# A change to a kernel

A Trainium2 kernel in raw Bass. Each change is traced through the code before it is run; then its result is given, and at the end why.

## The inputs

The reference program's inputs, by name, type and shape:

~~~text
L0_attn_x: float32 [4, 1024, 1024]
L0_attn_wq_w: float32 [1024, 1024]
L0_attn_wq_b: float32 [1024]
L0_attn_wk_w: float32 [1024, 256]
L0_attn_wk_b: float32 [256]
L0_attn_wv_w: float32 [1024, 256]
L0_attn_wv_b: float32 [256]
L0_attn_wo_w: float32 [1024, 1024]
L0_attn_wo_b: float32 [1024]
L0_ffn_router_w: float32 [4, 1024]
L0_ffn_A: float32 [4, 16, 1024]
L0_ffn_B: float32 [4, 1024, 16]
L0_c: float32 [4, 1024]
L0_wmod: float32 [1024, 6144]
~~~

## The kernel

This version passes the check below. Parts that the changes do not touch are left out, as marked.

~~~python
from contextlib import ExitStack
import concourse.bass as bass
from concourse import mybir
ALU = mybir.AluOpType
ACT = mybir.ActivationFunctionType
F32 = mybir.dt.float32
F32R = mybir.dt.float32r
BF16 = mybir.dt.bfloat16
AX_X = mybir.AxisListType.X
P = 128
EPS = 1e-5
GATE_FLOOR = 0.25
def is_int(i, value):
    return isinstance(i, int) and i == value
def adaln_block(nc, x, w_q, w_k, w_v, w_o, b_q, b_k, b_v, b_o, lora_in, lora_out, c_t, w_mod, ident_in, earlier_in, out):
    NTOK, D = x.shape
    NB = c_t.shape[2]
    S = NTOK // NB
    KT = D // P
    NKV = w_k.shape[1]
    HD = 32
    REP = D // NKV
    G = NKV // HD
# ... lines 24 to 29 left out
    NIT = NB * G
    q_hi_d = nc.dram_tensor("q_hi_d", (NIT, P, S), F32, kind="Internal").ap()
# ... lines 32 to 35 left out
    att_d = nc.dram_tensor("att_d", (NIT, P, S), F32, kind="Internal").ap()
# ... lines 37 to 48 left out
def project(nc, x, w_q, w_k, w_v, b_q, b_k, b_v, c_t, w_mod, ident_in, ident,
            q_hi_d, q_lo_d, k_hi_d, k_lo_d, v_d, mod_raw_d, mod_gate_d):
    NTOK, D = x.shape
    NB = c_t.shape[2]
    KT = D // P
    NKV = w_k.shape[1]
    KVT = NKV // P
    HD = 32
    G = NKV // HD
    NW = D + 2 * NKV
    BLK = 512
    HALF = 256
# ... lines 61 to 64 left out
    SLOTS = 4
# ... lines 66 to 93 left out
    with ExitStack() as ctx:
        def sb(name, shape, dt):
            return ctx.enter_context(nc.sbuf_tensor(name, shape, dt))
        def sem(name):
            return ctx.enter_context(nc.semaphore(name))
# ... lines 99 to 126 left out
        t_ps = ctx.enter_context(nc.psum_tensor("t_ps", [P, 2, 512], F32))
        o_ps = ctx.enter_context(nc.psum_tensor("o_ps", [P, OBANKS, 512], F32))
        m_ps = ctx.enter_context(nc.psum_tensor("m_ps", [P, 512], F32))
# ... lines 130 to 158 left out
        with nc.Block() as block:
# ... lines 160 to 235 left out
            def _(act):
# ... lines 237 to 239 left out
                def weights():
                    for ch in range(W_CHUNKS):
                        slot, kt = ch % SLOTS, ch // 2
# ... lines 243 to 247 left out
                def do(i, b, par, evs, vec):
                    for ev in evs:
                        if ev[0] == "stats":
                            half = i * 2 + (2 + ev[1])
                            act.wait_ge(stats_done, half + 1)
                            nc.scalar.activation(std[:, :], mv[:, :, 1], ACT.Sqrt, bias=eps[:, 0:1])\
                              .then_inc(std_done, 1)
                        elif ev[0] == "turn":
                            hf, kt = ev[1:]
                            tile = i * (2 * KT) + ((2 + hf) * KT + kt)
                            if kt == 0 and hf == 0 and not is_int(i, -1):
                                act.wait_ge(o_ready, i * NG)
                            act.wait_ge(h_ready, tile + 1)
                            nc.scalar.copy(h_hi[:, 1 - par, kt, hf * HALF:(hf + 1) * HALF], h_f[:, kt % 2, :])\
                              .then_inc(h_hi_done, 1)
                        elif ev[0] == "group" and ev[1] < QK:
                            g = ev[1]
                            act.wait_ge(o_taken, i * NG + (g + 1))
                            act.wait_ge(qk_out[g % 2], i * (32 * QK // 2) + 32 * (g // 2))
                            nc.scalar.copy(o_hi[:, g % 2, :], o_f[:, g % 2, :]).then_inc(o_hi_done, 1)
# ... lines 268 to 271 left out
            def _(pool):
                def weights():
                    for ch in range(W_CHUNKS):
                        slot, kt = ch % SLOTS, ch // 2
# ... lines 276 to 279 left out
                def do(i, b, par, evs, vec):
                    for ev in evs:
                        if ev[0] == "turn":
                            hf, kt = ev[1:]
                            tile = i * (2 * KT) + ((2 + hf) * KT + kt)
                            cols = slice(hf * HALF, (hf + 1) * HALF)
                            pool.wait_ge(h_hi_done, tile + 1)
                            nc.gpsimd.tensor_tensor(h_lo[:, 1 - par, kt, cols], h_f[:, kt % 2, :],
                                                    h_hi[:, 1 - par, kt, cols].bitcast(F32), ALU.subtract)\
                              .then_inc(h_lo_done, 1)
                        elif ev[0] == "group" and ev[1] < QK:
                            g = ev[1]
                            pool.wait_ge(o_hi_done, i * QK + (g + 1))
                            nc.gpsimd.tensor_tensor(o_lo[:, g % 2, :], o_f[:, g % 2, :],
                                                    o_hi[:, g % 2, :].bitcast(F32), ALU.subtract)\
                              .then_inc(o_lo_done, 1)
# ... lines 296 to 299 left out
            def _(dve):
                nc.vector.memset(eps[:, :], EPS)
                dve.wait_ge(c_exp, 1)
                nc.vector.tensor_scalar(cr[:, :, :], ce[:, :, :], 1.0, None, ALU.add).then_inc(c_step, 1)
                dve.wait_ge(c_step, 1)
                nc.vector.reciprocal(ce[:, :, :], cr[:, :, :]).then_inc(c_step, 1)
                dve.wait_ge(c_step, 2)
                nc.vector.tensor_tensor(cr[:, :, :], cs[:, :, :], ce[:, :, :], ALU.mult).then_inc(c_step, 1)
                dve.wait_ge(c_step, 3)
                nc.vector.tensor_copy(c_rep[:, :, :].rearrange("p k (b r) -> p k b r", b=NB),
                                      cr[:, :, :].unsqueeze(3).broadcast_to([P, KT, NB, 8])).then_inc(c_done, 1)
                def do(i, b, par, evs, vec):
                    for ev in evs:
                        if ev[0] == "stats":
                            half = i * 2 + (2 + ev[1])
                            dve.wait_ge(x_in, half * 16 + 16)
                            for t in range(HT):
                                for c in range(2):
                                    last = nc.vector.bn_stats(stats[:, t, c, :], xn[:, t, c * 512:(c + 1) * 512])
                            last.then_inc(ln_step, 1)
                            dve.wait_ge(ln_step, half * 2 + 1)
                            dve.sem_inc(waited, 1)
                            for t in range(HT):
                                last = nc.vector.bn_aggr(mv[:, t, :], stats[:, t, :, :].rearrange("p c s -> p (c s)"))
                            last.then_inc(stats_done, 1)
                        elif ev[0] == "norm":
                            half = i * 2 + (2 + ev[1])
                            dve.wait_ge(std_done, half + 1)
                            nc.vector.reciprocal(rstd[:, :], std[:, :]).then_inc(ln_step, 1)
                            dve.wait_ge(ln_step, half * 2 + 2)
                            for t in range(HT):
                                last = nc.vector.tensor_scalar(xn[:, t, :], xn[:, t, :], mv[:, t, 0:1],
                                                               rstd[:, t:t + 1], ALU.subtract, ALU.mult)
                            last.then_inc(xn_ready, 1)
                        elif ev[0] == "turn":
# ... lines 335 to 346 left out
                            at = b + par
                            nc.vector.tensor_scalar(h_f[:, kt % 2, :], t_ps[:, kt % 2, 0:HALF],
                                                    scale1[:, kt, bass.ds(at, 1)], shift[:, kt, bass.ds(at, 1)],
                                                    ALU.mult, ALU.add).then_inc(h_ready, 1)
                        elif ev[0] == "group":
                            g = ev[1]
                            dve.wait_ge(o_ready, i * NG + (g + 1))
                            bank = (par * NG + g) % OBANKS
                            if g < QK:
                                if not (is_int(i, 0) and g < 2):
                                    dve.wait_ge(o_lo_done, i * QK + (g - 1))
                                nc.vector.tensor_scalar(o_f[:, g % 2, :], o_ps[:, bank, :], bias_qk[:, g:g + 1],
                                                        None, ALU.add).then_inc(o_taken, 1)
                            else:
                                v = g - QK
                                dve.wait_ge(v_out[v % 2], i * (16 * VG // 2) + 16 * (v // 2))
                                nc.vector.tensor_tensor(v_f[:, v % 2, :], o_ps[:, bank, 0:NKV], bias_v[:, :],
                                                        ALU.add).then_inc(o_taken, 1)
                        elif ev == ("mod", 1):
# ... lines 366 to 373 left out
                            nc.vector.scalar_tensor_tensor(mmax[:, :], mrow[:, :], 0.0, mmax[:, :], ALU.is_ge, ALU.mult)
                            nc.vector.scalar_tensor_tensor(mmin[:, :], mrow[:, :], 0.0, mmin[:, :], ALU.is_lt, ALU.mult)\
                              .then_inc(row_step, 1)
                            dve.wait_ge(row_step, vec * 3 + 3)
                            nc.vector.tensor_tensor(mgate[:, :], mmax[:, :], mmin[:, :], ALU.add).then_inc(row_ready, 1)
# ... lines 379 to 381 left out
            def _(pe):
                pe.wait_ge(c_done, 1)
                for ch in range(MOD_CHUNKS):
                    pe.wait_ge(stage_in[ch % SLOTS], 16 * (ch // SLOTS + 1))
                    w = stage[:, ch % SLOTS, :].rearrange("p (k n) -> p k n", k=KT)
                    for kt in range(KT):
                        last = nc.tensor.matmul(m_ps[:, ch * NB:(ch + 1) * NB], w[:, kt, :], cr[:, kt, :],
                                                start=(kt == 0), stop=(kt == KT - 1))
                    last.then_inc(stage_used, 1)
                def do(i, b, par, evs, vec):
                    for ev in evs:
                        if ev[0] == "turn":
# ... lines 394 to 397 left out
                            if not (is_int(i, -1) and hf == 0 and kt < 2):
                                pe.wait_ge(h_ready, tile - 1)
                            for t in range(HT):
                                last = nc.tensor.transpose(t_ps[:, kt % 2, t * P:(t + 1) * P],
                                                           xn[:, t, kt * P:(kt + 1) * P], ident[:, :])
                            last.then_inc(turned, 1)
                        elif ev[0] == "group":
# ... lines 405 to 407 left out
                            if not (is_int(i, 0) and g < OBANKS):
                                pe.wait_ge(o_taken, i * NG + (g - OBANKS + 1))
                            bank = (par * NG + g) % OBANKS
                            for kt in range(KT):
                                for n, (h, w) in enumerate(((h_hi, w_hi), (h_hi, w_lo), (h_lo, w_hi))):
                                    begin, end = kt == 0 and n == 0, kt == KT - 1 and n == 2
                                    if g < QK:
                                        last = nc.tensor.matmul(o_ps[:, bank, :], w[:, kt, g * P:(g + 1) * P],
                                                                h[:, par, kt, :], start=begin, stop=end)
                                    else:
                                        v = g - QK
                                        last = nc.tensor.matmul(o_ps[:, bank, 0:NKV],
                                                                h[:, par, kt, v * P:(v + 1) * P],
                                                                w[:, kt, D + NKV:NW], start=begin, stop=end)
                            last.then_inc(o_ready, 1)
                        elif ev[0] == "mod":
                            part = ev[1]
                            if part == 0 and not (is_int(vec, 0)):
                                pe.wait_ge(row_ready, vec)
                            for s in range(SLOTS):
                                pe.wait_ge(stage_in[s], vec * 32 + (stage_base[s] + 16 * (part + 1)))
                                for j in range(4):
                                    last = nc.tensor.matmul(m_ps[32 * j:32 * j + 32, 0:HALF],
                                                            c_rep[:, part * SLOTS + s, :],
                                                            stage[:, s, j * HALF:(j + 1) * HALF],
                                                            start=(part == 0 and s == 0),
                                                            stop=(part == 1 and s == SLOTS - 1))
                                last.then_inc(stage_used, 1)
                stage_base = [16 * MOD_CHUNKS // SLOTS + sum(16 if ch % 2 == 0 else 32 for ch in range(W_CHUNKS)
                                                             if ch % SLOTS == s) for s in range(SLOTS)]
                do(-1, -1, 1, FIRST, None)
                pe.wait_ge(w_lo_done, W_CHUNKS)
                blocks(pe, do)
def attend(nc, w_o, ident, wo_hi, wo_lo, q_hi_d, q_lo_d, k_hi_d, k_lo_d, v_d, att_d):
    NIT, _, S = q_hi_d.shape
    HD = 32
    REP = P // HD
    KT = w_o.shape[0] // P
    D = w_o.shape[1]
# ... lines 447 to 479 stand in the diff
        def ps(name, shape):
# ... lines 481 to 498 stand in the diff
        a_sb = sb("a_sb", [P, 2, QW], F32)
        wo_st = sb("wo_st", [P, D], F32)
        st_ps = ps("st_ps", [P, 2, QW])
# ... lines 502 to 508 stand in the diff
        wo_lo_done = sem("wo_lo_done")
        consts = sem("consts")
        s_ready = sem("s_ready")
        max_done = sem("max_done")
        m_step = sem("m_step")
        m_made = sem("m_made")
        m_ready = sem("m_ready")
# ... lines 516 to 522 stand in the diff
        den_taken = sem("den_taken")
# ... lines 524 to 578 stand in the diff
                nc.gpsimd.memset(m_parts[:, :, :, :], 0.0)
                nc.gpsimd.tensor_copy(ident_b[:, :], ident[:, :]).then_inc(consts, 1)
                def split(n):
                    if not is_int(n, 0):
                        pool.wait_ge(wo_lo_done, n)
                    pool.dma_start(wo_st[:, :], w_o[bass.ds(n * P, P), :]).then_inc(wo_in, 16)
                    pool.wait_ge(wo_in, n * 16 + 16)
                    hi = wo_hi[:, bass.ds(n, 1), :].rearrange("p k n -> p (k n)")
                    lo = wo_lo[:, bass.ds(n, 1), :].rearrange("p k n -> p (k n)")
                    nc.gpsimd.tensor_copy(hi, wo_st[:, :]).then_inc(wo_hi_done, 1)
                    pool.wait_ge(wo_hi_done, n + 1)
                    nc.gpsimd.tensor_tensor(lo, wo_st[:, :], hi.bitcast(F32), ALU.subtract).then_inc(wo_lo_done, 1)
# ... lines 591 to 667 stand in the diff
                    dve.wait_ge(m_step, base + 3)
# ... lines 669 to 794 stand in the diff
    NB = mod_raw_d.shape[1]
    G = att_d.shape[0] // NB
    E = 4
    ER = lora_out.shape[0]
    R = ER // E
    LORA_SCALE = 4.0
    NT = NTOK // P
    TPB = NT // NB
    HW = 512
    XR = 8
    with ExitStack() as ctx:
        def sb(name, shape, dt):
            return ctx.enter_context(nc.sbuf_tensor(name, shape, dt))
        def ps(name, shape):
            return ctx.enter_context(nc.psum_tensor(name, shape, F32))
        def sem(name):
            return ctx.enter_context(nc.semaphore(name))
        ga = sb("ga", [P, NB, D], F32)
        up = sb("up", [ER, NB, D], F32)
# ... lines 814 to 821 left out
        ones = sb("ones2", [P, P], F32R)
# ... lines 823 to 842 left out
        total = sb("total", [P, 1], F32)
# ... lines 844 to 880 left out
        def slots(eng, do):
            for t in range(TPB):
                do(t, 0, t)
            with eng.Fori(1, NB) as b:
# ... lines 885 to 889 left out
        def tile_of(slot, b, t, lag):
            if isinstance(slot, int) and not 0 <= slot - lag < NT:
# ... lines 892 to 895 left out
        with nc.Block() as block:
            @block.sync
            def _(sp):
# ... lines 899 to 909 left out
                def do(slot, b, t):
                    now = tile_of(slot, b, t, 0)
                    if now:
                        T, b, t = now
                        u = t % 2
                        if not (is_int(T, 0) or is_int(T, 1)):
                            sp.wait_ge(a_lo_done, T - 1)
                        src = att_d.rearrange("i p s -> (i p) s")[bass.ds(b * (G * P), G * P), t * P:(t + 1) * P]
                        sp.dma_start(a_f[:, u, :, :], src.rearrange("(k p) s -> p k s", p=P)).then_inc(a_in[u], 16)
                        if not (isinstance(T, int) and T < 4):
                            sp.wait_ge(x1_ready, T - 3)
                        sp.dma_start(x_sb[:, t % 4, :], x[bass.ds(T * P, P), :]).then_inc(x_in[t % 4], 16)
                def both(slot, b, t):
                    do(slot, b, t)
                    old = tile_of(slot, b, t, LAG)
                    if old:
                        T, _, t = old
                        sp.wait_ge(y_ready, T * 2 + 2)
                        sp.dma_start(out[bass.ds(T * P, P), :], x1[:, t % XR, :]).then_inc(y_out[t % XR], 16)
# ... lines 929 to 933 left out
                def do(slot, b, t):
                    now = tile_of(slot, b, t, 0)
                    if now:
                        T, b, t = now
                        u = t % 2
                        pool.wait_ge(a_hi_done, T + 1)
                        nc.gpsimd.tensor_tensor(a_lo[:, u, :, :], a_f[:, u, :, :], a_hi[:, u, :, :].bitcast(F32),
                                                ALU.subtract).then_inc(a_lo_done, 1)
                slots(pool, do)
            @block.scalar
            def _(act):
                def do(slot, b, t):
                    now = tile_of(slot, b, t, 0)
                    if now:
                        T, _, tt = now
                        u = tt % 2
                        act.wait_ge(a_in[u], (T - u) * 8 + 16)
                        if not (is_int(T, 0) or is_int(T, 1)):
                            act.wait_ge(o_ready, T * 2 - 2)
                        nc.scalar.copy(a_hi[:, u, :, :], a_f[:, u, :, :]).then_inc(a_hi_done, 1)
                    now = tile_of(slot, b, t, 2)
                    if now:
                        act.wait_ge(var_done, now[0] + 1)
                        nc.scalar.activation(std[:, :], mv[:, 1:2], ACT.Sqrt, bias=eps[:, 0:1]).then_inc(std_done, 1)
                    now = tile_of(slot, b, t, 3)
                    if now:
                        act.wait_ge(low_ready, now[0] + 1)
                        nc.scalar.activation(ex[:, :], low[:, :], ACT.Exp).then_inc(ex_done, 1)
                    now = tile_of(slot, b, t, 2)
                    if now:
                        T, bb, tt = now
                        act.wait_ge(prep, 3)
                        act.wait_ge(turned, T + 1)
                        for kt in range(KT):
                            last = nc.scalar.activation(h_t[:, tt % 2, kt, :], t_ps[:, kt * P:(kt + 1) * P],
                                                        ACT.Identity, bias=batch(shift2, bb)[:, kt:kt + 1],
                                                        scale=batch(scale2, bb)[:, kt:kt + 1])
                        last.then_inc(h_ready, 1)
                    now = tile_of(slot, b, t, 3)
                    if now:
                        T, _, tt = now
                        act.wait_ge(gmid_turned, T + 1)
                        nc.scalar.copy(gmid_t[:, tt % 2, :], g_ps[0:ER, MID_T]).then_inc(gmid_taken, 1)
# ... lines 977 to 980 left out
            def _(dve):
# ... lines 982 to 996 left out
                def do(slot, b, t):
                    now = tile_of(slot, b, t, 2)
                    if now:
# ... lines 1000 to 1009 left out
                        for c in range(2):
                            last = nc.vector.bn_stats(stats[:, c, :], xs[:, c * HW:(c + 1) * HW])
# ... lines 1012 to 1061 left out
                def add(now, half):
                    T, _, tt = now
                    cols = slice(half * HW, (half + 1) * HW)
                    dve.wait_ge(d_ready, T * 2 + (half + 1))
                    nc.vector.tensor_tensor(x1[:, tt % XR, cols], d_ps[:, :], x1[:, tt % XR, cols], ALU.add)\
                      .then_inc(y_ready, 1)
# ... lines 1068 to 1168 left out
~~~

## The check

Each version is built for the chip and then run in the instruction-level simulator with its race detector on. The run must end, and the outputs must be finite and agree with the reference within bounds. A version can fail by a data race, a semaphore race, a deadlock, NaN or inf, wrong values, a read of memory that it has not written, or a refusal by the build. The simulator fills memory that was never written with NaN and refuses most reads of bytes that still belong to an earlier tile.

## Change 1, to the kernel above

~~~diff
--- before.py
+++ after.py
@@ -447,33 +447,48 @@
     SCALE = float(HD) ** -0.5
     QW = 512
     NQW = S // QW
+    HEADS = REP // NQW
+    NPAIR = NIT * REP // HEADS
     NKT = S // P
-    STEPS = NQW * NKT
+    STEPS = NKT
     TILES = STEPS * REP
     STACK = 3 * HD
     ROWS = STACK + 3
-    PT = NKT
+    QR = 4
     SUMMED = 6
     SUMS = SUMMED - 1
+    RAWS = NKT - SUMMED
     LATE_DEN = 3
     DIVIDE = 4
+    PIECES = 4
     LATE = 3
     ring = []
-    for j in range(REP):
+    for jj in range(HEADS):
         for t in range(NKT):
-            if j and t == LATE:
-                ring.append(("m", j - 1))
-            ring.append(("s", j, t))
-    ring.append(("m", REP - 1))
+            if t == LATE:
+                ring.append(("m", jj - 1))
+            ring.append(("s", jj, t))
     NRING = len(ring)
-    PLAN = {s: [] for s in range(STEPS)}
-    per_step = [3, 3, 2, 3, 3, 2, 3, 3, 3, 2, 2, 3, 3]
-    at = 0
-    for s, n in enumerate(per_step):
-        PLAN[s + 2] = list(range(at, at + n))
+    NS = HEADS * NKT
+    assert NRING % 2 == 0
+    AHEAD = 7
+    order = [(1, e) for e in range(AHEAD, NRING)] + [(2, e) for e in range(AHEAD)]
+    per_step = [2, 2, 3, 2, 2, 2, 3, 2]
+    PLAN, at = [], 0
+    for n in per_step:
+        PLAN.append(order[at:at + n])
         at += n
-    assert at == NRING - 1
-    PLAN[STEPS - 1] = [NRING - 1]
+    assert at == NRING
+    def exists(pair, e):
+        if isinstance(pair, int):
+            if ring[e] == ("m", -1):
+                return 1 <= pair <= NPAIR
+            return pair < NPAIR
+        return True
+    def s_index(e):
+        return sum(x[0] == "s" for x in ring[:e + 1])
+    def below(i, value):
+        return isinstance(i, int) and i < value
     with ExitStack() as ctx:
         def sb(name, shape, dt):
             return ctx.enter_context(nc.sbuf_tensor(name, shape, dt))
@@ -481,18 +496,18 @@
             return ctx.enter_context(nc.psum_tensor(name, shape, F32))
         def sem(name):
             return ctx.enter_context(nc.semaphore(name))
-        q_st = sb("q_st", [ROWS, 2, REP, S], F32R)
+        q_st = sb("q_st", [ROWS, QR, HEADS, S], F32R)
         k_st = sb("k_st", [ROWS, 2, S], F32R)
         v_sb = sb("v_sb", [P, 2, NKT, HD], F32)
-        p_t = sb("p_t", [P, PT, REP, QW], F32)
+        p_t = sb("p_t", [P, NKT, REP, QW], F32)
+        p_sum = sb("p_sum", [P, 2, REP, QW], F32)
         ones = sb("ones", [P, HD], F32)
         ident_b = sb("ident_b", [P, P], BF16)
-        mx = sb("mx", [P, 2, NKT], F32)
+        mx = sb("mx", [P, HEADS, NKT], F32)
         rest1 = sb("rest1", [P, NKT], F32)
         rest2 = sb("rest2", [P, NKT], F32)
-        m_parts = sb("m_parts", [P, 2, NKT, P], BF16)
+        m_parts = sb("m_parts", [P, HEADS, NKT, P], BF16)
         num_sb = sb("num_sb", [P, QW], F32)
-        p_sum = sb("p_sum", [P, 2, REP, QW], F32)
         den_t = sb("den_t", [P, QW // 32, 32], F32)
         rden_c = sb("rden_c", [P, QW // 32], F32)
         rden = sb("rden", [P, QW], F32)
@@ -502,7 +517,8 @@
         s_ps = ps("s_ps", [P, 2, S])
         num_ps = ps("num_ps", [P, QW])
         den_ps = ps("den_ps", [P, QW])
-        qk_in = [sem(f"qk_in{u}") for u in range(2)]
+        q_in = [sem(f"q_in{u}") for u in range(QR)]
+        k_in = [sem(f"k_in{u}") for u in range(2)]
         v_in = [sem(f"v_in{u}") for u in range(2)]
         wo_in = sem("wo_in")
         wo_hi_done = sem("wo_hi_done")
@@ -516,7 +532,8 @@
         m_put = sem("m_put")
         st_ready = sem("st_ready")
         exp_done = sem("exp_done")
-        pv_done = sem("pv_done")
+        num_done = sem("num_done")
+        den_done = sem("den_done")
         sum_done = sem("sum_done")
         sum_used = sem("sum_used")
         num_taken = sem("num_taken")
@@ -524,55 +541,64 @@
         rden_step = sem("rden_step")
         a_ready = sem("a_ready")
         a_out = [sem(f"a_out{u}") for u in range(2)]
-        def iterations(eng, do):
-            do(0, 0, True, True)
-            do(1, 1, False, True)
-            with eng.Fori(1, NIT // 2 - 1) as n:
-                do(n * 2, 0, False, True)
-                do(n * 2 + 1, 1, False, True)
-            do(NIT - 2, 0, False, True)
-            do(NIT - 1, 1, False, False)
-        def s_count(r):
-            return sum(e[0] == "s" for e in ring[:r])
-        def m_count(r):
-            return sum(e[0] == "m" for e in ring[:r])
-        NS, NM = s_count(NRING), m_count(NRING)
+        def pairs(eng, do):
+            for pair in range(QR):
+                do(pair, pair, pair // 2)
+            with eng.Fori(1, NPAIR // QR - 1) as n:
+                for slot in range(QR):
+                    do(n * QR + slot, slot, n * 2 + slot // 2)
+            for pair in range(NPAIR - QR, NPAIR):
+                do(pair, pair % QR, pair // 2)
+        def start(do):
+            for e in range(NRING):
+                do(0, 0, e)
+            for e in range(AHEAD):
+                do(1, 1, e)
         with nc.Block() as block:
             @block.sync
             def _(sp):
-                def load_qk(it, u):
+                def load_q(pair, slot):
                     for row, src in ((0, q_hi_d), (1, q_lo_d), (2, q_hi_d)):
-                        sp.dma_start(q_st[row * HD:(row + 1) * HD, u, :, :].bitcast(F32),
-                                     src.rearrange("i (j d) s -> (i j) d s", d=HD)[bass.ds(it * REP, REP)]
-                                     .rearrange("j d s -> d j s")).then_inc(qk_in[u], 16)
+                        sp.dma_start(q_st[row * HD:(row + 1) * HD, slot, :, :].bitcast(F32),
+                                     src.rearrange("i (j d) s -> (i j) d s", d=HD)[bass.ds(pair * HEADS, HEADS)]
+                                     .rearrange("j d s -> d j s")).then_inc(q_in[slot], 16)
+                def load_k(it, u):
                     for row, src in ((0, k_hi_d), (1, k_hi_d), (2, k_lo_d)):
                         sp.dma_start(k_st[row * HD:(row + 1) * HD, u, :].bitcast(F32), src[bass.ds(it * HD, HD), :])\
-                          .then_inc(qk_in[u], 16)
+                          .then_inc(k_in[u], 16)
                 def load_v(it, u):
                     sp.dma_start(v_sb[:, u, :, :], v_d.rearrange("i p t c -> (i p) t c")[bass.ds(it * P, P)])\
                       .then_inc(v_in[u], 16)
-                def store(half, par, it):
-                    sp.wait_ge(a_ready, half + 1)
-                    sp.dma_start(att_d.rearrange("i p s -> (i p) s")[bass.ds(it * P, P), par * QW:(par + 1) * QW],
-                                 a_sb[:, par, :]).then_inc(a_out[par], 16)
-                load_qk(0, 0)
+                def store(pair, slot):
+                    par = slot % 2
+                    sp.wait_ge(a_ready, pair + 1)
+                    for h in range(NQW):
+                        sp.dma_start(att_d.rearrange("i p s -> (i p) s")[bass.ds(pair * (HEADS * HD), HEADS * HD),
+                                                                         h * QW:(h + 1) * QW],
+                                     a_sb[h * HEADS * HD:(h + 1) * HEADS * HD, par, :]).then_inc(a_out[par], 16)
+                load_k(0, 0)
+                load_q(0, 0)
+                load_q(1, 1)
                 load_v(0, 0)
-                load_qk(1, 1)
-                def do(it, u, first, more):
-                    if not first:
-                        store(it * 2 - 1, 1, it - 1)
-                    if more:
-                        if not first:
-                            sp.wait_ge(pv_done, it * STEPS)
+                load_q(2, 2)
+                def do(pair, slot, it):
+                    u = slot // 2
+                    if not below(pair, 1):
+                        sp.wait_ge(st_ready, pair * TILES)
+                    if slot % 2 == 0 and not is_int(it, NIT - 1):
+                        load_k(it + 1, 1 - u)
+                    if below(pair, NPAIR - QR + 1) or not isinstance(pair, int):
+                        load_q(pair + (QR - 1), (slot + QR - 1) % QR)
+                    if not below(pair, 1):
+                        store(pair - 1, (slot - 1) % QR)
+                    if slot % 2 == 1 and not is_int(it, NIT - 1):
+                        if not below(pair, 2):
+                            sp.wait_ge(num_done, (pair - 1) * STEPS)
                         load_v(it + 1, 1 - u)
-                    store(it * 2, 0, it)
-                    if more and not is_int(it, NIT - 2):
-                        sp.wait_ge(st_ready, it * TILES + TILES)
-                        load_qk(it + 2, u)
-                iterations(sp, do)
-                store(2 * NIT - 1, 1, NIT - 1)
+                pairs(sp, do)
+                store(NPAIR - 1, QR - 1)
                 for u in range(2):
-                    sp.wait_ge(a_out[u], 16 * NIT)
+                    sp.wait_ge(a_out[u], 16 * NQW * NPAIR // 2)
             @block.gpsimd
             def _(pool):
                 nc.gpsimd.memset(ones[:, :], 1.0)
@@ -591,77 +617,77 @@
                 split(0)
                 with pool.Fori(1, KT) as n:
                     split(n)
-                def do(it, u, first, more):
-                    for h in range(NQW):
-                        half = it * 2 + h
-                        total = p_sum[:, h, :, :]
-                        for kt in range(1, SUMMED):
-                            pool.wait_ge(exp_done, it * TILES + ((h * NKT + kt) * REP + REP))
-                            if kt == 1:
-                                if not first:
-                                    pool.wait_ge(sum_used, half - 1)
-                                before = p_t[:, 0, :, :]
-                            else:
-                                pool.wait_ge(sum_done, half * SUMS + (kt - 1))
-                                before = total
-                            nc.gpsimd.tensor_tensor(total, before, p_t[:, kt, :, :], ALU.add).then_inc(sum_done, 1)
-                iterations(pool, do)
+                def do(pair, slot, it):
+                    total = p_sum[:, slot % 2, :, :]
+                    for kt in range(1, SUMMED):
+                        pool.wait_ge(exp_done, pair * TILES + (kt * REP + REP))
+                        if kt == 1:
+                            if not below(pair, 2):
+                                pool.wait_ge(sum_used, pair - 1)
+                            before = p_t[:, 0, :, :]
+                        else:
+                            pool.wait_ge(sum_done, pair * SUMS + (kt - 1))
+                            before = total
+                        nc.gpsimd.tensor_tensor(total, before, p_t[:, kt, :, :], ALU.add).then_inc(sum_done, 1)
+                pairs(pool, do)
             @block.scalar
             def _(act):
-                def put(it, u, r):
-                    j = ring[r][1]
-                    if j == 0 and not is_int(it, 0) and not is_int(it, 1):
-                        act.wait_ge(st_ready, it * TILES - TILES)
-                    act.wait_ge(m_ready, it * NM + (j + 1))
-                    nc.scalar.copy(q_st[STACK:ROWS, u, j, :], s_ps[STACK:ROWS, r % 2, :]).then_inc(m_put, 1)
-                for r in range(NRING):
-                    if ring[r][0] == "m":
-                        put(0, 0, r)
-                def take_num(half):
-                    act.wait_ge(pv_done, half * NKT + NKT)
-                    if not is_int(half, 0):
-                        act.wait_ge(a_ready, half)
+                def put(pair, slot, e):
+                    if ring[e][0] != "m" or not exists(pair, e):
+                        return
+                    jj = ring[e][1]
+                    if jj < 0:
+                        pair, slot, jj = pair - 1, (slot - 1) % QR, HEADS - 1
+                    if not below(pair, QR):
+                        act.wait_ge(st_ready, (pair - (QR - 1)) * TILES)
+                    act.wait_ge(m_ready, pair * HEADS + (jj + 1))
+                    nc.scalar.copy(q_st[STACK:ROWS, slot, jj, :], s_ps[STACK:ROWS, e % 2, :]).then_inc(m_put, 1)
+                start(put)
+                def take_num(pair):
+                    act.wait_ge(num_done, pair * STEPS + STEPS)
+                    if not below(pair, 1):
+                        act.wait_ge(a_ready, pair)
                     nc.scalar.copy(num_sb[:, :], num_ps[:, :]).then_inc(num_taken, 1)
-                def do(it, u, first, more):
+                def do(pair, slot, it):
                     for s in range(STEPS):
-                        if s % NKT == 1 and not (first and s == 1):
-                            take_num(it * 2 + (s // NKT - 1))
-                        if not (first and s < PT):
-                            act.wait_ge(pv_done, it * STEPS + (s - PT + 1))
-                            if s % NKT < SUMMED:
-                                act.wait_ge(sum_done, it * (2 * SUMS) + ((s // NKT - 1) * SUMS + max(s % NKT, 1)))
-                        for j in range(REP):
-                            tile = it * TILES + (s * REP + j)
-                            act.wait_ge(st_ready, tile + 1)
-                            nc.scalar.activation(p_t[:, s % PT, j, :], st_ps[:, j % 2, :], ACT.Exp, scale=SCALE)\
+                        if s == 1 and not below(pair, 1):
+                            take_num(pair - 1)
+                        if not below(pair, 1):
+                            act.wait_ge(num_done, (pair - 1) * STEPS + (s + 1))
+                            if s < SUMMED:
+                                act.wait_ge(sum_done, (pair - 1) * SUMS + max(s, 1))
+                            else:
+                                act.wait_ge(den_done, (pair - 1) * RAWS + (s - SUMMED + 1))
+                        for c in range(REP):
+                            act.wait_ge(st_ready, pair * TILES + (s * REP + c + 1))
+                            nc.scalar.activation(p_t[:, s, c, :], st_ps[:, c % 2, :], ACT.Exp, scale=SCALE)\
                               .then_inc(exp_done, 1)
-                        if more:
-                            for r in PLAN[s]:
-                                if ring[r][0] == "m":
-                                    put(it + 1, 1 - u, r)
-                iterations(act, do)
-                take_num(2 * NIT - 1)
+                        for ahead, e in PLAN[s]:
+                            put(pair + ahead, (slot + ahead) % QR, e)
+                pairs(act, do)
+                take_num(NPAIR - 1)
             @block.vector
             def _(dve):
                 nc.vector.memset(k_st[STACK:ROWS, :, :].bitcast(F32), 1.0).then_inc(consts, 1)
                 dve.wait_ge(consts, 2)
-                def entry(it, u, r):
-                    if ring[r][0] != "s":
+                def entry(pair, slot, e):
+                    if ring[e][0] != "s" or not exists(pair, e):
                         return
-                    j, t = ring[r][1:]
-                    dve.wait_ge(s_ready, it * NS + (j * NKT + t + 1))
-                    nc.vector.tensor_reduce(mx[:, j % 2, t:t + 1], s_ps[:, r % 2, :], AX_X, ALU.max)\
+                    jj, t = ring[e][1:]
+                    done = jj * NKT + t + 1
+                    dve.wait_ge(s_ready, pair * NS + done)
+                    nc.vector.tensor_reduce(mx[:, jj, t:t + 1], s_ps[:, e % 2, :], AX_X, ALU.max)\
                       .then_inc(max_done, 1)
                     if t < NKT - 1:
                         return
-                    dve.wait_ge(max_done, it * NS + (j * NKT + t + 1))
-                    if not (is_int(it, 0) and j < 2):
-                        dve.wait_ge(m_ready, it * NM + (j - 1))
-                    part = [m_parts[:, j % 2, :, STACK + n] for n in range(3)]
-                    base = it * (4 * REP) + 4 * j
-                    nc.vector.tensor_scalar(part[0], mx[:, j % 2, :], -1.0, None, ALU.mult).then_inc(m_step, 1)
+                    dve.wait_ge(max_done, pair * NS + done)
+                    if not below(pair, 1):
+                        dve.wait_ge(m_ready, (pair - 1) * HEADS + (jj + 1))
+                    part = [m_parts[:, jj, :, STACK + n] for n in range(3)]
+                    base = pair * (4 * HEADS) + 4 * jj
+                    nc.vector.tensor_scalar(part[0], mx[:, jj, :], -1.0, None, ALU.mult).then_inc(m_step, 1)
                     dve.wait_ge(m_step, base + 1)
-                    nc.vector.scalar_tensor_tensor(rest1[:, :], mx[:, j % 2, :], -1.0, part[0], ALU.mult,
+                    nc.vector.scalar_tensor_tensor(rest1[:, :], mx[:, jj, :], -1.0, part[0], ALU.mult,
                                                    ALU.subtract).then_inc(m_step, 1)
                     dve.wait_ge(m_step, base + 2)
                     nc.vector.tensor_copy(part[1], rest1[:, :]).then_inc(m_step, 1)
@@ -669,126 +695,128 @@
                     nc.vector.tensor_tensor(rest2[:, :], rest1[:, :], part[1], ALU.subtract).then_inc(m_step, 1)
                     dve.wait_ge(m_step, base + 4)
                     nc.vector.tensor_copy(part[2], rest2[:, :]).then_inc(m_made, 1)
-                for r in range(NRING):
-                    entry(0, 0, r)
-                def divide(half, par):
-                    dve.wait_ge(sum_used, half + 1)
-                    nc.vector.transpose(den_t[:, :, :].rearrange("p c r -> p (c r)"), den_ps[:, :]).then_inc(den_taken, 1)
-                    dve.wait_ge(den_taken, half + 1)
-                    nc.vector.reciprocal(rden_c[:, :], den_t[:, :, 0]).then_inc(rden_step, 1)
-                    dve.wait_ge(rden_step, half * 2 + 1)
-                    nc.vector.transpose(rden[:, :], rden_c[:, :].unsqueeze(2).broadcast_to([P, QW // 32, 32]))\
-                      .then_inc(rden_step, 1)
-                    dve.wait_ge(rden_step, half * 2 + 2)
-                    dve.wait_ge(num_taken, half + 1)
-                    if not (is_int(half, 0) or is_int(half, 1)):
-                        dve.wait_ge(a_out[par], (half - par) * 8)
-                    nc.vector.tensor_tensor(a_sb[:, par, :], num_sb[:, :], rden[:, :], ALU.mult).then_inc(a_ready, 1)
-                def do(it, u, first, more):
+                start(entry)
+                def divide(pair, par, piece):
+                    if piece == 0:
+                        dve.wait_ge(sum_used, pair + 1)
+                        nc.vector.transpose(den_t[:, :, :].rearrange("p c r -> p (c r)"), den_ps[:, :])\
+                          .then_inc(den_taken, 1)
+                    elif piece == 1:
+                        dve.wait_ge(den_taken, pair + 1)
+                        nc.vector.reciprocal(rden_c[:, :], den_t[:, :, 0]).then_inc(rden_step, 1)
+                    elif piece == 2:
+                        dve.wait_ge(rden_step, pair * 2 + 1)
+                        nc.vector.transpose(rden[:, :], rden_c[:, :].unsqueeze(2).broadcast_to([P, QW // 32, 32]))\
+                          .then_inc(rden_step, 1)
+                    else:
+                        dve.wait_ge(rden_step, pair * 2 + 2)
+                        dve.wait_ge(num_taken, pair + 1)
+                        if not below(pair, 2):
+                            dve.wait_ge(a_out[par], (pair - par) * (8 * NQW))
+                        nc.vector.tensor_tensor(a_sb[:, par, :], num_sb[:, :], rden[:, :], ALU.mult)\
+                          .then_inc(a_ready, 1)
+                def do(pair, slot, it):
                     for s in range(STEPS):
-                        if s % NKT == DIVIDE and not (first and s == DIVIDE):
-                            divide(it * 2 + (s // NKT - 1), (s // NKT - 1) % 2)
-                        if more:
-                            for r in PLAN[s]:
-                                entry(it + 1, 1 - u, r)
-                iterations(dve, do)
-                divide(2 * NIT - 1, 1)
+                        if s >= DIVIDE and not below(pair, 1):
+                            divide(pair - 1, (slot - 1) % 2, s - DIVIDE)
+                        for ahead, e in PLAN[s]:
+                            entry(pair + ahead, (slot + ahead) % QR, e)
+                pairs(dve, do)
+                for piece in range(PIECES):
+                    divide(NPAIR - 1, (NPAIR - 1) % 2, piece)
             @block.tensor
             def _(pe):
                 pe.wait_ge(consts, 2)
-                def entry(it, u, r):
-                    if r >= 2:
-                        before = r - 2
-                        kind, s_n, m_n = ring[before][0], s_count(before) + 1, m_count(before) + 1
-                        if kind == "s":
-                            pe.wait_ge(max_done, it * NS + s_n)
-                        else:
-                            pe.wait_ge(m_put, it * NM + m_n)
-                    elif not is_int(it, 0):
-                        if r == 0:
-                            pe.wait_ge(max_done, it * NS)
-                        else:
-                            pe.wait_ge(m_put, it * NM)
-                    if ring[r][0] == "s":
-                        j, t = ring[r][1:]
-                        if r == 0:
-                            pe.wait_ge(qk_in[u], (it - u) * 48 + 96)
+                def entry(pair, slot, e):
+                    if not exists(pair, e):
+                        return
+                    if is_int(pair, NPAIR):
+                        pe.wait_ge(max_done, NPAIR * NS)
+                    elif e < 2:
+                        if not below(pair, 1):
+                            pe.wait_ge(max_done, (pair - 1) * NS + s_index(NRING - 2 + e))
+                    elif ring[e - 2][0] == "s" or not exists(pair, e - 2):
+                        pe.wait_ge(max_done, pair * NS + s_index(e - 2))
+                    else:
+                        pe.wait_ge(m_put, pair * HEADS + (ring[e - 2][1] + 1))
+                    if ring[e][0] == "s":
+                        jj, t = ring[e][1:]
+                        if e == 0:
+                            pe.wait_ge(q_in[slot], (pair - slot) * (48 // QR) + 48)
+                            if slot % 2 == 0:
+                                pe.wait_ge(k_in[slot // 2], (pair - slot) * (48 // QR) + 48)
                         for n in range(NQW):
-                            last = nc.tensor.matmul(s_ps[:, r % 2, n * QW:(n + 1) * QW],
-                                                    q_st[0:STACK, u, j, t * P:(t + 1) * P],
-                                                    k_st[0:STACK, u, n * QW:(n + 1) * QW], start=True, stop=True)
+                            last = nc.tensor.matmul(s_ps[:, e % 2, n * QW:(n + 1) * QW],
+                                                    q_st[0:STACK, slot, jj, t * P:(t + 1) * P],
+                                                    k_st[0:STACK, slot // 2, n * QW:(n + 1) * QW],
+                                                    start=True, stop=True)
                         last.then_inc(s_ready, 1)
                     else:
-                        j = ring[r][1]
-                        pe.wait_ge(m_made, it * NM + (j + 1))
+                        jj = ring[e][1]
+                        pe.wait_ge(m_made, pair * HEADS + (jj + 1))
                         for t in range(NKT):
-                            last = nc.tensor.matmul(s_ps[:, r % 2, t * P:(t + 1) * P], m_parts[:, j % 2, t, :],
-                                                    ident_b[:, :], start=True, stop=True)
+                            last = nc.tensor.matmul(s_ps[:, e % 2, t * P:(t + 1) * P],
+                                                    m_parts[:, jj % HEADS, t, :], ident_b[:, :], start=True, stop=True)
                         last.then_inc(m_ready, 1)
-                for r in range(NRING):
-                    entry(0, 0, r)
-                def scores(it, u, s, j):
-                    tile = it * TILES + (s * REP + j)
-                    if not (is_int(it, 0) and s == 0 and j < 2):
-                        pe.wait_ge(exp_done, tile - 1)
+                start(entry)
+                def scores(pair, slot, s, c):
+                    h, jj = c // HEADS, c % HEADS
+                    if not (below(pair, 1) and s == 0 and c < 2):
+                        pe.wait_ge(exp_done, pair * TILES + (s * REP + c - 1))
+                    if s == 0 and h == 0:
+                        pe.wait_ge(m_put, pair * HEADS + (jj + 1))
+                    nc.tensor.matmul(st_ps[:, c % 2, :], k_st[:, slot // 2, s * P:(s + 1) * P],
+                                     q_st[:, slot, jj, h * QW:(h + 1) * QW], start=True, stop=True)\
+                      .then_inc(st_ready, 1)
+                def add_num(pair, slot, s):
+                    pe.wait_ge(exp_done, pair * TILES + (s * REP + REP))
                     if s == 0:
-                        pe.wait_ge(m_put, it * NM + (j + 1))
-                    half, kt = s // NKT, s % NKT
-                    nc.tensor.matmul(st_ps[:, j % 2, :], k_st[:, u, kt * P:(kt + 1) * P],
-                                     q_st[:, u, j, half * QW:(half + 1) * QW], start=True, stop=True)\
-                      .then_inc(st_ready, 1)
-                def add(it, u, s, which):
-                    kt = s % NKT
-                    half = it * 2 + s // NKT
-                    raw = kt >= SUMMED
-                    if which == "num":
-                        pe.wait_ge(exp_done, it * TILES + (s * REP + REP))
-                        if s == 0:
-                            pe.wait_ge(v_in[u], (it - u) * 8 + 16)
-                        if kt == 0 and not is_int(half, 0):
-                            pe.wait_ge(num_taken, half)
-                        for j in range(REP):
-                            last = nc.tensor.matmul(num_ps[j * HD:(j + 1) * HD, :], v_sb[:, u, kt, :],
-                                                    p_t[:, s % PT, j, :], start=kt == 0, stop=kt == NKT - 1)
-                        if not raw:
-                            last.then_inc(pv_done, 1)
-                    elif raw:
-                        if kt == SUMMED and not is_int(half, 0):
-                            pe.wait_ge(den_taken, half)
-                        for j in range(REP):
-                            last = nc.tensor.matmul(den_ps[j * HD:(j + 1) * HD, :], ones[:, :],
-                                                    p_t[:, s % PT, j, :], start=kt == SUMMED, stop=False)
-                        last.then_inc(pv_done, 1)
-                def add_sum(half, par):
-                    pe.wait_ge(sum_done, half * SUMS + SUMS)
-                    for j in range(REP):
-                        last = nc.tensor.matmul(den_ps[j * HD:(j + 1) * HD, :], ones[:, :], p_sum[:, par, j, :],
+                        if slot % 2 == 0:
+                            pe.wait_ge(v_in[slot // 2], (pair - slot) * (16 // QR) + 16)
+                        if not below(pair, 1):
+                            pe.wait_ge(num_taken, pair)
+                    for c in range(REP):
+                        last = nc.tensor.matmul(num_ps[c * HD:(c + 1) * HD, :], v_sb[:, slot // 2, s, :],
+                                                p_t[:, s, c, :], start=s == 0, stop=s == NKT - 1)
+                    last.then_inc(num_done, 1)
+                def add_den(pair, s):
+                    if s == SUMMED and not below(pair, 1):
+                        pe.wait_ge(den_taken, pair)
+                    for c in range(REP):
+                        last = nc.tensor.matmul(den_ps[c * HD:(c + 1) * HD, :], ones[:, :], p_t[:, s, c, :],
+                                                start=s == SUMMED, stop=False)
+                    last.then_inc(den_done, 1)
+                def add_sum(pair, par):
+                    pe.wait_ge(sum_done, pair * SUMS + SUMS)
+                    for c in range(REP):
+                        last = nc.tensor.matmul(den_ps[c * HD:(c + 1) * HD, :], ones[:, :], p_sum[:, par, c, :],
                                                 start=False, stop=True)
                     last.then_inc(sum_used, 1)
-                def do(it, u, first, more):
+                def do(pair, slot, it):
                     for s in range(STEPS):
-                        plan = PLAN[s] if more else []
-                        prev = (it, u, s - 1) if s else (it - 1, 1 - u, STEPS - 1)
-                        scores(it, u, s, 0)
-                        scores(it, u, s, 1)
-                        for r in plan[:1]:
-                            entry(it + 1, 1 - u, r)
-                        if not (first and s == 0):
-                            add(*prev, "num")
-                        scores(it, u, s, 2)
-                        scores(it, u, s, 3)
-                        for r in plan[1:2]:
-                            entry(it + 1, 1 - u, r)
-                        if not (first and s == 0):
-                            add(*prev, "den")
-                        if s % NKT == LATE_DEN and not (first and s == LATE_DEN):
-                            add_sum(it * 2 + (s // NKT - 1), (s // NKT - 1) % 2)
-                        for r in plan[2:]:
-                            entry(it + 1, 1 - u, r)
-                iterations(pe, do)
-                add(NIT - 1, 1, STEPS - 1, "num")
-                add(NIT - 1, 1, STEPS - 1, "den")
-                add_sum(2 * NIT - 1, 1)
+                        plan = PLAN[s]
+                        before = (pair, slot, s - 1) if s else (pair - 1, (slot - 1) % QR, STEPS - 1)
+                        is_first = below(pair, 1) and s == 0
+                        scores(pair, slot, s, 0)
+                        for ahead, e in plan[:1]:
+                            entry(pair + ahead, (slot + ahead) % QR, e)
+                        scores(pair, slot, s, 1)
+                        if not is_first:
+                            add_num(*before)
+                        scores(pair, slot, s, 2)
+                        for ahead, e in plan[1:2]:
+                            entry(pair + ahead, (slot + ahead) % QR, e)
+                        scores(pair, slot, s, 3)
+                        if not is_first and before[2] >= SUMMED:
+                            add_den(before[0], before[2])
+                        if s == LATE_DEN and not below(pair, 1):
+                            add_sum(pair - 1, (slot - 1) % 2)
+                        for ahead, e in plan[2:]:
+                            entry(pair + ahead, (slot + ahead) % QR, e)
+                pairs(pe, do)
+                add_num(NPAIR - 1, QR - 1, STEPS - 1)
+                add_den(NPAIR - 1, STEPS - 1)
+                add_sum(NPAIR - 1, 1)
 def finish(nc, x, b_o, lora_in, lora_out, earlier_in, ident, wo_hi, wo_lo, att_d, mod_raw_d, mod_gate_d, out):
     NTOK, D = x.shape
     KT = D // P
~~~

### Trace

1. The hunks, in order.
- Constants: one iteration becomes two pairs. HEADS, NPAIR, STEPS=NKT, QR=4, RAWS and PIECES are new. `ring`, `order`, `PLAN`, `exists`, `s_index` and `below` are rebuilt.
- Buffers: `q_st` [99,4,HEADS,S], `p_t` [P,NKT,REP,QW], `p_sum` moved, `mx` and `m_parts` indexed by HEADS.
- Semaphores: `qk_in` splits into `q_in[4]` and `k_in[2]`, and `pv_done` into `num_done` and `den_done`.
- Loops: `iterations` becomes `pairs` plus `start`.
- SP: `load_q`, `load_k`, `load_v` and `store` are re-timed, with two DMAs per store.
- Pool: sums once per pair. ACT: `put`, `take_num` and the `p_t` waits. DVE: `entry`, and `divide` in four pieces. PE: `entry`, `scores`, `add_num`, `add_den`, `add_sum`.

2. Sizes. REP=128//32=4. The plan lists of the old version (16 steps, 8 per half, `half = it*2+h`) give NQW=2, S=1024, NKT=8. So HEADS=2, NPAIR=2·NIT, TILES=32, NS=16, RAWS=2. `q_st` is 4·2·1024·4 = 32 KiB per partition, as 2·4·1024·4 was. `p_t` stays 64 KiB; `mx` and `m_parts` are unchanged. PSUM: `st_ps` 2 banks, `s_ps` 4, `num_ps` 1, `den_ps` 1, total 8. Five more semaphores are few beside the 256 on the core, of which some are reserved.

3. Ring. e0-2 = s(0,0..2), e3 = m(-1), e4-8 = s(0,3..7), e9-11 = s(1,0..2), e12 = m(0), e13-17 = s(1,3..7). NRING=18 is even, so parity e%2 carries across pairs. The plan totals 18: step 0 (1,7),(1,8); step 1 (1,9),(1,10); step 2 (1,11..13); step 3 (1,14),(1,15); step 4 (1,16),(1,17); step 5 (2,0),(2,1); step 6 (2,2..4); step 7 (2,5),(2,6). `start` covers all of pair 0 and e0..6 of pair 1, which joins pair 0's step 0.

4. Is an `s_ps` slot rewritten early? e0 waits `(pair-1)*16 + s_index(16)`, offset 15, and e16 is the 15th s. e1 waits offset 16. e4 waits 3 for e2. e5 follows m(-1) and waits `m_put >= pair*2`, exactly the puts through (pair-1, head 1). e14 waits pair*2+1. In pair 0, e3 is absent, so e5 waits `max_done >= 3`, covering e1 (the second) and already issued. Closed.

5. Ends of the ring. `exists(NPAIR, 3)` is true and other entries of NPAIR are false. Pair NPAIR-2, step 6, issues it and waits `max_done >= NPAIR*16`; DVE finished e17 of NPAIR-1 at step 4. For NPAIR-1, pair+2 = NPAIR+1 is excluded. The loop's largest pair is NPAIR-5, so its lookahead stays below NPAIR and the symbolic `True` is right. NPAIR//4 is whole if NIT is even, which the old two-way loop also needed.

6. m path. DVE's `base = pair*8+4*jj` matches four `m_step` increments per head; the fifth operation increments `m_made`. PE waits `pair*2+jj+1`; for jj=-1 that is pair*2, and `jj % HEADS` gives 1. Reuse of `m_parts[jj]` waits `m_ready >= (pair-1)*2+jj+1`; (pair-1,1) is issued at (pair,e3), before (pair,e17). `mx` reads finish under the `m_step` waits. `rest2` is rewritten only after later s entries behind the m matmul, which waited for `m_made`. Closed.

7. `put`. For e3 it shifts to pair-1, slot-1, head 1. Reusing rows 96:99 waits `st_ready >= (pair-3)*32`, all scores of pair-4, the slot's former owner. `scores` at s=0 waits pair*2+1 and pair*2+2; h=1 follows these on PE. Those puts belong to steps 2 and 6 of the preceding pair.

8. Can PE and ACT block each other? PE's (2,5) at step 7 waits for the put of (2,3). ACT puts after step 6's four exps, and PE issued that step's scores 3 and its m matmul earlier. (1,14) at step 3 likewise depends on step 2. During `start`, ACT runs (0,12) and (1,3) first. No cycle.

9. Are q loads safe? `do(pair)` waits `st_ready >= pair*32`, then fills the slot of pair-1. Its score matmuls finished, and its s entries came earlier on PE. First trips: q0,q1,q2 up front, q3 in do(0), q4 in do(1). (2,0) in pair 2 wants `q_in[0] >= (4-0)*12+48 = 96`, two rounds of three DMAs. Each round is issued after the previous round's consumers, so no partial completion of another round can satisfy the count. Last load: pair NPAIR-4 fetches NPAIR-1.

10. k and v. At even pairs `load_k(it+1,1-u)` replaces it-1 after pair-1's scores; k is needed at step 5. `k_in` counts match 96 for pair 4. `load_v` at odd pairs waits `num_done >= (pair-1)*8`, through pair-2, exactly it-1's readers; v is needed in step 1 of the next pair. do(1) first waits `a_ready >= 1`, produced at DVE step 7 of pair 1, needing only q3, already queued. `v_in` for pair 4: 4·4+16=32. Closed.

11. Does `p_t` reuse lose a reader? ACT waits `num_done (pair-1)*8+s+1`. For s<6 it also waits `sum_done`, max(s,1), covering Pool's joint read of entries 0 and 1; for s=6,7 it waits `den_done` +1,+2. `add_den` reads after `add_num` waited for `exp_done`. The producer for s=7 sits in PE step 0 of the next pair, so ACT step 7 gets it. Pool's first sum waits `sum_used >= pair-1`, releasing pair-2's `p_sum` slot.

12. num, den and divide. `take_num(pair-1)` at ACT step 1 waits `num_done pair*8`; PE added it at step 0. PE's next start=True, in step 1, waits `num_taken pair`. Its `a_ready pair-1` wait comes from DVE step 7 of pair-1. den: raws at step 7 and step 0, the sum at step 3, DVE's transpose at step 4 on `sum_used pair`, next start at step 7 on `den_taken pair`. So one group is open per bank and quadrant. Is `rden` overwritten at piece 2 while pair-2's multiply reads it? `sum_used` follows step 2's `exp_done`, which follows ACT's wait on that `a_ready`. Closed.

13. Output mapping. c=h*2+jj puts half h at partitions 64h, and `store` reads those 64 rows. att row pair*64+jj*32 equals it*128+(pair%2)*64+jj*32, matching q head pair*2+jj. `a_out` gains 32 per store; the wait (pair-par)*16 equals all earlier stores of that parity. The final wait 16·NPAIR matches NPAIR/2 stores of 32. The tails of PE, ACT, DVE and SP each handle NPAIR-1 once.

14. Weighing. No count, slot or dependency was found wrong. The riskiest access is the `q_st` refill three pairs ahead, closed by `sp.wait_ge(st_ready, pair * TILES)`. The ring's cross-pair m entry is closed by `m_put >= pair*2`. Residual risk lies in register use of the larger set of loop expressions, which the Trainium skill does not say. A pass is expected.

Verdict before the run: it passes the check (chance of passing: 88 in 100).

### Result

The version passed the check.

## Why change 1 passed

A near version deadlocked:

~~~text
DeadlockException: Deadlock detected!
simulate(): machine quiescent with 9 timeline(s) still parked — deadlock:
  The program has branches, so an instruction said to be still to come may never run.
  Core 0: PE is stuck at I-10161 (EventSemaphore, just before kernel.py:756): max_done (Sem145) is 1024 and must be >= 1026. Everything found on this core that adds to it has run; DVE I-7513 (TensorReduce, kernel.py:679) is the last in program order.
[cut]
~~~

From that version to this one:

~~~diff
--- before.py
+++ after.py
@@ -731,5 +731,7 @@
                     if not exists(pair, e):
                         return
-                    if e < 2:
+                    if is_int(pair, NPAIR):
+                        pe.wait_ge(max_done, NPAIR * NS)
+                    elif e < 2:
                         if not below(pair, 1):
                             pe.wait_ge(max_done, (pair - 1) * NS + s_index(NRING - 2 + e))
~~~

The easiest place to break is the end of the ring. Head 1's m entry now belongs to the following pair's ring, so `exists` lets `("m", -1)` run at pair NPAIR, where no s entry exists. PE issues it in pair NPAIR-2, step 6, as (2,3). Its `s_ps` slot was last read by DVE for e17 of pair NPAIR-1, the 16th s entry, so the right wait is `pe.wait_ge(max_done, NPAIR * NS)`. DVE reaches that total at step 4 of the same pair.

The near version lacks that branch. There e=3 falls to `ring[e - 2][0] == "s"`, which waits for `pair * NS + s_index(1)`. The message prints 1024 present and 1026 required. With NS=16 that gives NPAIR=64, and 64·16+2=1026. The two extra increments would come from e0 and e1 of pair 64, which `return pair < NPAIR` excludes, so PE parks for ever. The last adder named is DVE's TensorReduce.

The deciding rule comes from the code and the message: a semaphore wait must not exceed the increments that will be issued. Elsewhere in the ring, `m_put` at `pair * HEADS` holds back e5, and the `q_st` refill waits for `st_ready, pair * TILES`. The simulator pass shows nothing about the chip.

The trace in hindsight. The forecast was right. Step 5 decided it: it found that only the m entry exists at NPAIR, that it waits `max_done >= NPAIR*16`, and that DVE reaches this at step 4. The message's 1024 confirms that product, with NPAIR=64. Steps 3 and 4 supply the ring positions and counts, and they recount correctly. Step 14's doubt about register use of the loop expressions is settled for this build, which succeeded. Step 2's shapes were inferred from the old plan's 16 steps, and the printed total agrees with NS=16.

To carry over. When a software-pipelined ring moves an entry into the next iteration's sequence, evaluate its slot-reuse wait at the one-past-the-end iteration and compare the value with the total increments that its existence test allows.
